# A change to a kernel

A Trainium2 kernel in Tile. Each change is traced through the code before it is run; then its result is given, and at the end why.

## The inputs

From the reference program:

~~~python
kernel_name = 'mk_xattn_seq_d2_seqx_r2_f949a3'
~~~

The reference program's inputs, by name, type and shape:

~~~text
x: float32 [8, 100, 640]
ctx_2048: float32 [8, 722, 1024]
fside_S_0: float32 [100]
L0_xattn_Wq: float32 [640, 640]
L0_xattn_Wk: float32 [640, 1024]
L0_xattn_Wv: float32 [640, 1024]
L0_xattn_Wk_ip: float32 [640, 1024]
L0_xattn_Wv_ip: float32 [640, 1024]
L0_xattn_Wo: float32 [640, 640]
L0_xattn_bo: float32 [640]
L1_xattn_Wq: float32 [640, 640]
L1_xattn_Wk: float32 [1024, 640]
L1_xattn_Wv: float32 [1024, 640]
L1_xattn_Wk_ip: float32 [1024, 640]
L1_xattn_Wv_ip: float32 [1024, 640]
L1_xattn_Wout: float32 [640, 640]
L1_xattn_bout: float32 [640]
~~~

## The kernel

This version passes the check below. Parts that the changes do not touch are left out, as marked.

~~~python
import math
from contextlib import ExitStack
import concourse.bass as bass
import concourse.tile as tile
from concourse import mybir
from concourse.masks import make_identity
from concourse._compat import with_exitstack
F32 = mybir.dt.float32
AF = mybir.ActivationFunctionType
ALU = mybir.AluOpType
AX = mybir.AxisListType
P = 128
B = 8
S = 100
C = 640
CC = 1024
NT = 77
NI = 645
NL = NI - 5 * P
NK = NI + NT
SA = 64
KA = 512
KB = NK - KA
H = 20
D = C // H
NC_ = C // P
NCC = CC // P
NTAIL = NL + NT
SCALE = 1.0 / math.sqrt(D)
SEM_SCALE = 0.5
NU = 2 * B
HC = C // 2
HK = NCC // 2
NB = 5
BLOCKS = [(j * P, (j + 1) * P if j < NB - 1 else NI) for j in range(NB)]
NX = NI - (NB - 1) * P
BIG = [(0, 256), (256, 512), (512, NI)]
PAIRS = [(2 * i, 2 * i + 1) for i in range(NU // 2 - 1)]
GROUPS = [list(p) for p in PAIRS] + [[NU - 2], [NU - 1]]
# ... lines 40 to 57 left out
):
    nc = tc.nc
    PSUM = bass.MemoryType.PSUM
    const = ctx.enter_context(tc.tile_pool(name="const", bufs=1))
    wpool = ctx.enter_context(tc.tile_pool(name="w", bufs=1))
    cpool = ctx.enter_context(tc.tile_pool(name="ctx", bufs=2))
    dram = ctx.enter_context(tc.tile_pool(name="scratch", bufs=1, space=bass.MemoryType.DRAM))
    kt_d = [[dram.tile([P, B * NT], F32, tag=f"kt{l}_{c}", name=f"kt_d{l}_{c}") for c in range(NC_)] for l in range(2)]
    vt_d = [dram.tile([B * NT, C], F32, tag=f"vt{l}", name=f"vt_d{l}") for l in range(2)]
    vl_d = [dram.tile([B * NL, C], F32, tag=f"vl{l}", name=f"vl_d{l}") for l in range(2)]
    x1_d = [dram.tile([P, 2, NC_, S], F32, tag=f"x1_{g}", name=f"x1_d{g}") for g in range(B // 2)]
    q_d = [
        [dram.tile([P, 2, NC_, S], F32, tag=f"q{l}_{g}", name=f"q_d{l}_{g}") for g in range(B // 2)] for l in range(2)
    ]
    k_d = [dram.tile([P, NC_, NI], F32, tag=f"k_{u}", name=f"k_d{u}") for u in range(NU)]
    v_d = [dram.tile([NB * P, C], F32, tag=f"v_{u}", name=f"v_d{u}") for u in range(NU)]
    g_d = [dram.tile([NT, NI], F32, tag=f"g_{b}", name=f"g_d{b}") for b in range(B)]
    ident = const.tile([P, P], F32, tag="ident", name="ident")
    make_identity(nc, ident)
    bias_sb = const.tile([P, 2, NC_], F32, tag="bias", name="bias_sb")
    mask_sb = const.tile([S, 2], F32, tag="mask", name="mask_sb")
    nc.vector.memset(mask_sb[:, 0:1], 1.0)
    W = {}
    def load_quarters(kind, src, n):
        rows = src.rearrange("(k p) n -> p k n", p=P)
        for i in range(2):
            for j in range(2):
                load_quarter(kind, rows, n, i, j)
    def load_quarter(kind, rows, n, i, j):
        t = wpool.tile([P, HK, n], F32, tag=f"w{kind}{i}{j}", name=f"w{kind}{i}{j}")
        nc.sync.dma_start(t, rows[:, HK * i : HK * (i + 1), n * j : n * (j + 1)])
        W[kind, f"b{i + 1}{j + 1}"] = t
    def weight_sums(kind, n, engines):
        b11, b12, b21, b22 = (W[kind, f"b{x}"] for x in ("11", "12", "21", "22"))
        t2, t3, t4 = (wpool.tile([P, HK, n], F32, tag=f"w{kind}t{x}", name=f"w{kind}t{x}") for x in (2, 3, 4))
        W[kind, "t1"], W[kind, "t2"], W[kind, "t3"], W[kind, "t4"] = b12, t2, t3, t4
        first, then = engines
        first.tensor_tensor(t3, b22, b12, ALU.subtract)
        first.tensor_tensor(t2, t3, b11, ALU.add)
        then.tensor_tensor(b12, b12, b11, ALU.subtract)
        then.tensor_tensor(t4, b21, t2, ALU.subtract)
    def load_wv(src):
        load_quarters("v", src, HC)
    def load_wk(src):
        load_quarters("k", src, 2 * P)
        W["k", 4] = wpool.tile([P, NCC, P], F32, tag="wk4", name="wk4")
        nc.sync.dma_start(W["k", 4], src.rearrange("(k p) n -> p k n", p=P)[:, :, 4 * P :])
    def load_x(us, n0, n1):
        t = cpool.tile([P, 2, NCC, NX], F32, tag="x", name=f"x_{us[0]}_{n0}")
        for i, u in enumerate(us):
            nc.sync.dma_start(t[:, i, :, : n1 - n0], ip_t[u % B].rearrange("k p n -> p k n")[:, :, n0:n1])
        return t
    def product_ps(name):
        return pj[0].tile([P, 512], F32, tag="pj", name=name)
# ... lines 112 to 114 left out
        ps = {}
        n = c11.free_size()
        def flat(which):
            a = ps[which][:, :n]
            return a if len(c11.shape) == 2 else a.rearrange("p (r n) -> p r n", r=c11.shape[1])
        def first():
            ps["a"] = product_ps(f"{name}_a")
            product(ps["a"], 1, False)
            nc.scalar.copy(c11, flat("a"))
        def sixth():
            ps["b"] = product_ps(f"{name}_b")
            product(ps["b"], 6, False)
            nc.vector.tensor_tensor(c12, flat("b"), c11, ALU.add)
        def second():
            product(ps["a"], 2, True)
            nc.scalar.copy(c11, flat("a"))
        def seventh():
            ps["c"] = product_ps(f"{name}_c")
            product(ps["c"], 7, False)
            nc.vector.tensor_tensor(c21, flat("c"), c12, ALU.add)
        def fifth():
            ps["d"] = product_ps(f"{name}_d")
            product(ps["d"], 5, False)
            nc.vector.tensor_tensor(c22, flat("d"), c21, ALU.add)
        def fourth():
            ps["e"] = product_ps(f"{name}_e")
            product(ps["e"], 4, False)
            nc.vector.tensor_tensor(c21, flat("e"), c21, ALU.add)
        def third():
            product(ps["d"], 3, True)
            nc.vector.tensor_tensor(c12, flat("d"), c12, ALU.add)
        return [first, sixth, second, seventh, fifth, fourth, third]
    WHICH = {1: "b11", 2: "b21", 3: "b22", 4: "t4", 5: "t1", 6: "t2", 7: "t3"}
    def token_sums(a11, a12, a21, a22, s1, s2, s3, s4):
        nc.vector.tensor_tensor(s1, a21, a22, ALU.add)
        nc.vector.tensor_tensor(s2, s1, a11, ALU.subtract)
        nc.gpsimd.tensor_tensor(s3, a11, a21, ALU.subtract)
        nc.gpsimd.tensor_tensor(s4, a12, s2, ALU.subtract)
        return {1: a11, 2: a12, 3: s4, 4: a22, 5: s1, 6: s2, 7: s3}
    TH = B * NT // 2
    TR = TH - 2 * P
    with ExitStack() as es:
        fp = es.enter_context(tc.tile_pool(name="first", bufs=1))
        pj.append(es.enter_context(tc.tile_pool(name="ps_first", bufs=8, space=PSUM)))
        xt = fp.tile([P, B, NC_, S], F32, tag="x", name="xt")
        wq0 = []
        nc.sync.dma_start(xt[:, :4], x_t[:, :4])
        for k in range(NC_):
            t = fp.tile([P, C], F32, tag="wq", name=f"wq0_{k}", bufs=NC_)
# ... lines 164 to 166 left out
        text = fp.tile([P, NCC, B * NT], F32, tag="text", name="text")
# ... lines 168 to 173 left out
        left_sb = fp.tile([P, NCC, B * NL], F32, tag="left", name="left_sb")
# ... lines 175 to 177 left out
        for c in range(NC_):
            t = fp.tile([P, B * S], F32, tag="q", name=f"q0_{c}", bufs=2)
# ... lines 180 to 194 left out
        st = fp.tile([P, 4, HK, TH], F32, tag="s", name="s_text")
# ... lines 196 to 199 left out
        def text_k(l):
            t = fp.tile([P, 2, 512], F32, tag="ev", name=f"kt4_{l}", bufs=2)
# ... lines 202 to 210 left out
            for r in range(2):
                t = fp.tile([P, 2, 2, C // 2], F32, tag="evs", name=f"kt_{l}_{r}", bufs=2)
                def product(ps, which, go_on, r=r):
                    for k in range(HK):
                        nc.tensor.matmul(
                            ps[:, :TH], lhsT=W["k", WHICH[which]][:, k, r * P : (r + 1) * P],
                            rhs=sums[which][:, k, :],
                            start=(k == 0 and not go_on), stop=(k == HK - 1), skip_group_check=True,
                        )
# ... lines 220 to 227 left out
        def text_v(l):
            t = fp.tile([P, 2, 512], F32, tag="ev", name=f"vtr_{l}", bufs=2)
# ... lines 230 to 245 left out
        def text_v_blocks(l):
            for r in range(2):
                t = fp.tile([P, 2, 2, HC], F32, tag="evs", name=f"vt_{l}_{r}", bufs=2)
                def product(ps, which, go_on, r=r):
                    for k in range(HK):
                        nc.tensor.matmul(
                            ps[:, :HC], lhsT=sums[which][:, k, r * P : (r + 1) * P], rhs=W["v", WHICH[which]][:, k, :],
                            start=(k == 0 and not go_on), stop=(k == HK - 1), skip_group_check=True,
                        )
                for f in seven(f"psvt_{l}_{r}", product, tuple(t[:, h, m] for h in range(2) for m in range(2))):
                    f()
                for h in range(2):
                    nc.gpsimd.dma_start(
                        vt_d[l][h * TH + r * P : h * TH + (r + 1) * P, :].rearrange("r (m n) -> r m n", m=2), t[:, h]
                    )
        wl = {}
        def load_left(l):
            for k in range(NCC):
                wl[l, k] = fp.tile([P, C], F32, tag="wl", name=f"wl_{l}_{k}", bufs=NCC)
                nc.sync.dma_start(wl[l, k], wvi[l][k * P : (k + 1) * P, :])
        def left_v(l):
            ps = product_ps(f"psvl_{l}")
            for k in range(NCC):
                for m in range(2):
                    nc.tensor.matmul(
                        ps[64 * m : 64 * m + B * NL, :HC], lhsT=left_sb[:, k, :],
                        rhs=wl[l, k][:, m * HC : (m + 1) * HC],
                        start=(k == 0), stop=(k == NCC - 1),
                    )
            t = fp.tile([P, HC], F32, tag="evl", name=f"vl_{l}", bufs=1)
            for m in range(2):
                rows = slice(64 * m, 64 * m + B * NL)
                nc.scalar.copy(t[rows], ps[rows, :HC])
                nc.gpsimd.dma_start(vl_d[l][:, m * HC : (m + 1) * HC], t[rows])
        def sums_of(kind):
            weight_sums(kind, {"v": HC, "k": 2 * P}[kind], (nc.vector, nc.gpsimd))
        with tc.manual_schedule(engines={mybir.EngineType.PE}):
            sums_of("k")
            text_k(0)
            load_wk(wkt[1])
            text_v(0)
            sums_of("v")
            load_left(0)
            text_v_blocks(0)
            load_wv(wvt[1])
            sums_of("k")
            text_k(1)
            load_wk(wki[0])
            left_v(0)
            text_v(1)
            sums_of("v")
            load_left(1)
            text_v_blocks(1)
            load_wv(wvi[0])
            sums_of("k")
            sums_of("v")
            left_v(1)
    ps_sc = ctx.enter_context(tc.tile_pool(name="ps_sc", bufs=1, space=PSUM))
    ps_pt = ctx.enter_context(tc.tile_pool(name="ps_pt", bufs=2, space=PSUM))
    pj[0] = ctx.enter_context(tc.tile_pool(name="ps_pj", bufs=2, space=PSUM))
    spool = ctx.enter_context(tc.tile_pool(name="sums", bufs=1))
    opool = ctx.enter_context(tc.tile_pool(name="made", bufs=2))
    kpool = ctx.enter_context(tc.tile_pool(name="k", bufs=2))
    vpool = ctx.enter_context(tc.tile_pool(name="v", bufs=2))
    tpool = ctx.enter_context(tc.tile_pool(name="tail", bufs=2))
    ppool = ctx.enter_context(tc.tile_pool(name="p", bufs=2))
    stat = ctx.enter_context(tc.tile_pool(name="stat", bufs=3))
    one = ctx.enter_context(tc.tile_pool(name="one", bufs=1))
    ks, vs, qs_, vts, sems, texts, kt5 = {}, {}, {}, {}, {}, {}, {}
    group_of = {u: (g, us.index(u)) for g, us in enumerate(GROUPS) for u in us}
    hsg, resg = {}, {}
    def load_q(u):
        l, b = divmod(u, B)
        t = tpool.tile([P, NC_, S], F32, tag="q", name=f"q_{u}")
        nc.sync.dma_start(t, q_d[l][b // 2][:, b % 2])
        qs_[u] = t
    def load_vt(u):
        l, b = divmod(u, B)
        t = tpool.tile([NTAIL, C], F32, tag="vt", name=f"vt_{u}")
        nc.sync.dma_start(t[:NL], vl_d[l][b * NL : (b + 1) * NL, :])
        nc.sync.dma_start(t[NL:], vt_d[l][b * NT : (b + 1) * NT, :])
        vts[u] = t
    def load_k(u, c):
        l, b = divmod(u, B)
        t = kpool.tile([P, NK], F32, tag="k", name=f"k_{u}_{c}")
        if u < LAST or c < 2:
            nc.sync.dma_start(t[:, :NI], k_d[u][:, c, :])
        nc.sync.dma_start(t[:, NI:], kt_d[l][c][:, b * NT : (b + 1) * NT])
        ks[u, c] = t
    def load_v(u, c):
        t = vpool.tile([P, NB, P], F32, tag="v", name=f"v_{u}_{c}")
        nc.sync.dma_start(t, v_d[u].rearrange("(j p) n -> p j n", p=P)[:, :, c * P : (c + 1) * P])
        vs[u, c] = t
    def load_sem(u):
        b = u % B
        t = one.tile([P, NC_, NT], F32, tag="kt5", name=f"kt5_{u}")
        for c in range(NC_):
            nc.sync.dma_start(t[:, c, :], kt_d[1][c][:, b * NT : (b + 1) * NT])
        kt5[u] = t
    def load_g(u):
        t = one.tile([NT, NI], F32, tag="g", name=f"g_{u}")
        nc.sync.dma_start(t, g_d[u % B])
        texts[u] = t
    def load_res(g):
        us = GROUPS[g]
        l, b = divmod(us[0], B)
        t = one.tile([P, 2, NC_, S], F32, tag="res", name=f"res_{g}")
        n = len(us)
        if l == 0:
            nc.sync.dma_start(t[:, :n], x_t[:, b : b + n])
        else:
            nc.sync.dma_start(t[:, :n], x1_d[b // 2][:, b % 2 : b % 2 + n])
        resg[g] = t
    def pair_tasks(us):
        l = us[0] // B
        tasks, xs = [], {}
        if l:
            text = {}
            def load_text():
                text[0] = one.tile([P, NCC, 2 * NT], F32, tag="textt", name=f"textt_{us[0]}")
                b = us[0] % B
                nc.sync.dma_start(text[0], text_t.rearrange("k p n -> p k n")[:, :, b * NT : (b + 2) * NT])
            tasks.append((0.0, load_text))
        for j, (n0, n1) in enumerate(BLOCKS):
            n = n1 - n0
            sums, vo, ko = {}, {}, {}
            def begin(j=j, n=n, sums=sums, vo=vo, ko=ko):
                if j == 0:
                    xs[0] = load_x(us, *BLOCKS[0])
                if j + 1 < NB:
                    xs[j + 1] = load_x(us, *BLOCKS[j + 1])
                x = xs[j][:, :, :, :n]
                t = spool.tile([P, 4, HK, NX], F32, tag="s", name=f"s_{us[0]}_{j}")
                a11, a12, a21, a22 = (x[:, i, HK * h : HK * (h + 1)] for i in range(2) for h in range(2))
                sums.update(token_sums(a11, a12, a21, a22, *(t[:, i, :, :n] for i in range(4))))
                vo[0] = opool.tile([P, 2, C], F32, tag="vo", name=f"vo_{us[0]}_{j}")
                ko[0] = opool.tile([P, 2, NC_, NX], F32, tag="ko", name=f"ko_{us[0]}_{j}")
            def last_k(j=j, n=n, ko=ko):
                ps = product_ps(f"psk4_{us[0]}_{j}")
                for k in range(NCC):
                    nc.tensor.matmul(
                        ps[:, : 2 * n], lhsT=W["k", 4][:, k, :], rhs=xs[j][:, :, k, :n],
                        start=(k == 0), stop=(k == NCC - 1),
                    )
                nc.scalar.copy(ko[0][:, :, 4, :n], ps[:, : 2 * n].rearrange("p (i n) -> p i n", i=2))
            def text_by_image(i, j=j, n0=n0, n=n):
                ps = product_ps(f"psg_{us[i]}_{j}")
                for k in range(NCC):
                    nc.tensor.matmul(
                        ps[:NT, :n], lhsT=text[0][:, k, i * NT : (i + 1) * NT], rhs=xs[j][:, i, k, :n],
                        start=(k == 0), stop=(k == NCC - 1),
                    )
                t = one.tile([NT, NX], F32, tag="gst", name=f"gst_{us[i]}_{j}", bufs=2)
                nc.scalar.copy(t[:, :n], ps[:NT, :n])
                nc.gpsimd.dma_start(g_d[us[i] % B][:, n0 : n0 + n], t[:, :n])
            def v_product(ps, which, go_on, sums=sums):
                for k in range(HK):
                    nc.tensor.matmul(
                        ps[:, :HC], lhsT=sums[which][:, k, :P], rhs=W["v", WHICH[which]][:, k, :],
                        start=(k == 0 and not go_on), stop=(k == HK - 1), skip_group_check=True,
                    )
            def k_product(ps, which, go_on, sums=sums, n=n):
                for r in range(2):
                    for k in range(HK):
                        nc.tensor.matmul(
                            ps[:, r * n : (r + 1) * n],
                            lhsT=W["k", WHICH[which]][:, k, r * P : (r + 1) * P], rhs=sums[which][:, k, :],
                            start=(r == 0 and k == 0 and not go_on), stop=(k == HK - 1), skip_group_check=True,
                        )
            def v_step(i, j=j, vo=vo, made={}, v_product=v_product):
                if i == 0:
                    o = vo[0]
                    made[j] = seven(
                        f"psv_{us[0]}_{j}", v_product, (o[:, 0, :HC], o[:, 0, HC:], o[:, 1, :HC], o[:, 1, HC:])
                    )
                made[j][i]()
                if i == 6:
                    for h, u in enumerate(us):
                        nc.gpsimd.dma_start(v_d[u][j * P : (j + 1) * P, :], vo[0][:, h])
            def k_step(i, j=j, n0=n0, n=n, ko=ko, made={}, k_product=k_product):
                if i == 0:
                    o = ko[0]
                    made[j] = seven(
                        f"psk_{us[0]}_{j}", k_product,
                        tuple(o[:, h, 2 * m : 2 * m + 2, :n] for h in range(2) for m in range(2)),
                    )
                made[j][i]()
                if i == 6:
                    for h, u in enumerate(us):
                        nc.gpsimd.dma_start(k_d[u][:, :, n0 : n0 + n], ko[0][:, h, :, :n])
            tasks.append((0.0, begin))
            tasks.append((3.6, last_k))
            if l:
                tasks += [(1.8, lambda i=i, f=text_by_image: f(i)) for i in range(2)]
            steps = [
                [(2.15, lambda i=i, f=v_step: f(i)) for i in range(7)],
                [(1.8, lambda i=i, f=k_step: f(i)) for i in range(7)],
            ]
            tasks += steps[1] + steps[0] if us[0] == 0 and j == 0 else steps[0] + steps[1]
        return tasks
    def big_block(u, m):
        n0, n1 = BIG[m]
        if m < 2:
            t = cpool.tile([P, NCC, 2 * NX], F32, tag="x", name=f"x_{u}_{n0}")
        else:
            t = spool.tile([P, NCC, 2 * NX], F32, tag="s", name=f"x_{u}_{n0}")
        nc.sync.dma_start(t[:, :, : n1 - n0], ip_t[u % B].rearrange("k p n -> p k n")[:, :, n0:n1])
        return t
    def plain_product(dst, n, lhs, rhs, name):
        ps = product_ps(name)
        m = dst.shape[0]
        for k in range(NCC):
            nc.tensor.matmul(ps[:m, :n], lhsT=lhs(k), rhs=rhs(k), start=(k == 0), stop=(k == NCC - 1))
        nc.scalar.copy(dst, ps[:m, :n])
    def wk_plain(c):
        def w(k):
            if c == 4:
                return W["k", 4][:, k]
            return W["k", f"b{k // HK + 1}{c // 2 + 1}"][:, k % HK, c % 2 * P : (c % 2 + 1) * P]
        return w
    def single_tasks(u):
        tasks, xs, text = [], {}, {}
        def begin():
            b = u % B
            for m in range(3):
                xs[m] = big_block(u, m)
            text[0] = one.tile([P, NCC, 2 * NT], F32, tag="textt", name=f"textt_{u}")
            nc.sync.dma_start(text[0][:, :, :NT], text_t.rearrange("k p n -> p k n")[:, :, b * NT : (b + 1) * NT])
        def k_one(c, m):
            n0, n1 = BIG[m]
            t = opool.tile([P, 256], F32, tag="ko", name=f"ko1_{u}_{c}_{m}")
            plain_product(t[:, : n1 - n0], n1 - n0, wk_plain(c), lambda k: xs[m][:, k, : n1 - n0], f"psk1_{u}_{c}_{m}")
            nc.gpsimd.dma_start(k_d[u][:, c, n0:n1], t[:, : n1 - n0])
        def v_one(j, h):
            t = opool.tile([P, HC], F32, tag="vo", name=f"vo1_{u}_{j}_{h}")
            at = j % 2 * P
            plain_product(
                t, HC, lambda k: xs[j // 2][:, k, at : at + P],
                lambda k: W["v", f"b{k // HK + 1}{h + 1}"][:, k % HK], f"psv1_{u}_{j}_{h}",
            )
            nc.gpsimd.dma_start(v_d[u][j * P : (j + 1) * P, h * HC : (h + 1) * HC], t)
        def text_one(m):
            n0, n1 = BIG[m]
            t = one.tile([NT, 2 * NX], F32, tag="gst", name=f"gst_{u}_{m}", bufs=2)
            plain_product(
                t[:, : n1 - n0], n1 - n0, lambda k: text[0][:, k, :NT], lambda k: xs[m][:, k, : n1 - n0],
                f"psg_{u}_{m}",
            )
            nc.gpsimd.dma_start(g_d[u % B][:, n0:n1], t[:, : n1 - n0])
        tasks.append((0.0, begin))
        for m in range(3):
            n = BIG[m][1] - BIG[m][0]
            tasks += [(0.0137 * n, lambda c=c, m=m: k_one(c, m)) for c in range(NC_)]
            tasks.append((0.0137 * n, lambda m=m: text_one(m)))
            tasks += [(4.3, lambda j=j, h=h: v_one(j, h)) for j in range(2 * m, min(2 * m + 2, NB)) for h in range(2)]
        return tasks
    LAST = NU - 1
    def last_tasks():
        u, b = LAST, LAST % B
        xs, wv, text = {}, {}, {}
        def begin():
            for m in range(3):
                xs[m] = big_block(u, m)
            text[0] = one.tile([P, NCC, 2 * NT], F32, tag="textt", name=f"textt_{u}")
            nc.sync.dma_start(text[0][:, :, :NT], text_t.rearrange("k p n -> p k n")[:, :, b * NT : (b + 1) * NT])
            for c, (tag, n) in enumerate((("wvt2", HC), ("wvt3", HC), ("wvt4", HC), ("wkt2", 2 * P), ("wkt3", 2 * P))):
                t = wpool.tile([P, HK, n], F32, tag=tag, name=f"wvl_{c}")
                t = t[:, :, : 2 * P].rearrange("p a (b n) -> p a b n", b=2)
                src = wvi[1].rearrange("(a b p) n -> p a b n", p=P, b=2)
                for a in range(HK):
                    nc.sync.dma_start(t[:, a], src[:, a, :, c * P : (c + 1) * P])
                wv[c] = t
        def text_one(m):
            n0, n1 = BIG[m]
            t = one.tile([NT, 2 * NX], F32, tag="gst", name=f"gst_{u}_{m}", bufs=2)
            plain_product(
                t[:, : n1 - n0], n1 - n0, lambda k: text[0][:, k, :NT], lambda k: xs[m][:, k, : n1 - n0],
                f"psg_{u}_{m}",
            )
            nc.gpsimd.dma_start(g_d[b][:, n0:n1], t[:, : n1 - n0])
        def k_one(c, m):
            n0, n1 = BIG[m]
            n = n1 - n0
            if c < 2:
                dst = opool.tile([P, 256], F32, tag="ko", name=f"ko1_{u}_{c}_{m}")[:, :n]
            else:
                if m == 0:
                    load_k(u, c)
                dst = ks[u, c][:, n0:n1]
            plain_product(dst, n, wk_plain(c), lambda k: xs[m][:, k, :n], f"psk1_{u}_{c}_{m}")
            if c < 2:
                nc.gpsimd.dma_start(k_d[u][:, c, n0:n1], dst)
        def v_one(c, j):
            if c < 2:
                dst = opool.tile([P, P], F32, tag="vo", name=f"vo1_{u}_{c}_{j}")
            else:
                if j == 0:
                    vs[u, c] = vpool.tile([P, NB, P], F32, tag="v", name=f"v_{u}_{c}")
                dst = vs[u, c][:, j, :]
            at = j % 2 * P
            plain_product(
                dst, P, lambda k: xs[j // 2][:, k, at : at + P], lambda k: wv[c][:, k // 2, k % 2], f"psv1_{u}_{c}_{j}"
            )
            if c < 2:
                nc.gpsimd.dma_start(v_d[u][j * P : (j + 1) * P, c * P : (c + 1) * P], dst)
        n = [b - a for a, b in BIG]
        return (
            [(0.0, begin)] + [(0.0137 * n[m], lambda m=m: text_one(m)) for m in range(3)],
            [[(0.0137 * n[m], lambda c=c, m=m: k_one(c, m)) for m in range(3)] for c in range(NC_)],
            [[(1.8, lambda c=c, j=j: v_one(c, j)) for j in range(NB)] for c in range(NC_)],
        )
    sem_state = {}
    def sem_logits(u):
        ps = ps_pt.tile([P, 512], F32, tag="pt", name=f"psm1_{u}")
        for c in range(NC_):
            nc.tensor.matmul(
                ps[:S, :NT], lhsT=qs_[u][:, c, :], rhs=kt5[u][:, c, :], start=(c == 0), stop=(c == NC_ - 1)
            )
        st = stat.tile([S, 3], F32, tag="sst", name=f"sst_{u}", bufs=2)
        tp = one.tile([S, NT], F32, tag="tp", name=f"tp_{u}")
        nc.vector.tensor_reduce(st[:, 0:1], ps[:S, :NT], AX.X, ALU.max, negate=True)
        nc.scalar.activation(tp, ps[:S, :NT], AF.Exp, bias=st[:, 0:1], accum_out=st[:, 1:2])
        nc.vector.reciprocal(st[:, 2:3], st[:, 1:2])
        nc.vector.tensor_scalar(tp, tp, st[:, 2:3], None, ALU.mult)
        sem_state[u] = tp
    def sem_transpose(u):
        ps = ps_pt.tile([P, 512], F32, tag="pt", name=f"psm2_{u}")
        nc.tensor.transpose(ps[:NT, :S], sem_state[u], ident[:S, :S])
        tpt = one.tile([NT, S], F32, tag="tpt", name=f"tpt_{u}")
        nc.scalar.copy(tpt, ps[:NT, :S])
        sem_state[u] = tpt
    def sem_scores(u, g):
        if g == 0:
            sems[u] = tpool.tile([S, NI], F32, tag="sem", name=f"sem_{u}")
        n0, n1 = ((0, 323), (323, NI))[g]
        ps = ps_pt.tile([P, 512], F32, tag="pt", name=f"psm4_{u}_{g}")
        nc.tensor.matmul(ps[:S, : n1 - n0], lhsT=sem_state[u], rhs=texts[u][:, n0:n1], start=True, stop=True)
        nc.scalar.activation(sems[u][:, n0:n1], ps[:S, : n1 - n0], AF.Copy, scale=SEM_SCALE * SCALE)
    wos, qst = {}, {}
    def load_wo(kind, src, g):
        for c in range(NC_):
            t = wpool.tile([P, NC_, P], F32, tag="wo", name=f"{kind}_{g}_{c}", bufs=2)
            nc.sync.dma_start(t, src.rearrange("(k p) n -> p k n", p=P)[:, :, c * P : (c + 1) * P])
            wos[kind, g, c] = t
    def out_piece(g, c):
        us = GROUPS[g]
        l, n = us[0] // B, len(us)
        res, cols = resg[g], len(us) * S
        ps = ps_pt.tile([P, 512], F32, tag="pt", name=f"pso_{g}_{c}")
        for k in range(NC_):
            nc.tensor.matmul(
                ps[:, :cols], lhsT=wos["o", g, c][:, k, :], rhs=hsg[g][:, :n, k, :],
                start=(k == 0), stop=(k == NC_ - 1),
            )
        r = res[:, :n, c, :]
        nc.vector.scalar_tensor_tensor(
            r, ps[:, :cols].rearrange("p (b s) -> p b s", s=S), bias_sb[:, l, c : c + 1], r, ALU.add, ALU.add
        )
        if l:
            b = us[0] % B
            nc.gpsimd.dma_start(out.rearrange("b p c s -> p b c s")[:, b : b + n, c, :], r)
        elif c == NC_ - 1:
            nc.gpsimd.dma_start(x1_d[g], res)
    def q_piece(g, c):
        if c == 0:
            qst[g] = one.tile([P, 2, NC_, S], F32, tag="qst", name=f"qst_{g}")
        ps = ps_pt.tile([P, 512], F32, tag="pt", name=f"psq1_{g}_{c}")
        for k in range(NC_):
            nc.tensor.matmul(
                ps[:, : 2 * S], lhsT=wos["q", g, c][:, k, :], rhs=resg[g][:, :, k, :],
                start=(k == 0), stop=(k == NC_ - 1),
            )
        nc.scalar.activation(
            qst[g][:, :, c, :], ps[:, : 2 * S].rearrange("p (b s) -> p b s", s=S), AF.Copy, scale=SCALE
        )
        if c == NC_ - 1:
            nc.gpsimd.dma_start(q_d[1][g], qst[g])
    last_w, last_ps = {}, []
    def last_out_weights():
        for i, (tag, n) in enumerate((("wv00", HC), ("wv10", HC), ("wv11", HC))):
            t = wpool.tile([P, HK, n], F32, tag=tag, name=f"wol_{i}").rearrange("p a n -> p (a n)")
            for h in range(2):
                c = 2 * i + h
                if c < NC_:
                    w = t[:, h * C : (h + 1) * C].rearrange("p (k n) -> p k n", k=NC_)
                    nc.sync.dma_start(w, wo[1].rearrange("(k p) n -> p k n", p=P)[:, :, c * P : (c + 1) * P])
                    last_w[c] = w
        r = resg[len(GROUPS) - 1][:, 0]
        nc.gpsimd.tensor_tensor(r, r, bias_sb[:, 1].unsqueeze(2).to_broadcast([P, NC_, S]), ALU.add)
    def last_out(ks_):
        for k in ks_:
            for c in range(NC_):
                nc.tensor.matmul(
                    last_ps[0][:, c * S : (c + 1) * S], lhsT=last_w[c][:, k, :], rhs=hsg[len(GROUPS) - 1][:, 0, k, :],
                    start=(k == 0 and c == 0), stop=(k == NC_ - 1), skip_group_check=True,
                )
    def last_out_begin():
        last_ps.append(product_ps("pso_last"))
        last_out(range(NC_ - 1))
    def last_out_end():
        last_out([NC_ - 1])
        r = resg[len(GROUPS) - 1][:, 0].rearrange("p c s -> p (c s)")
        nc.vector.tensor_tensor(r, last_ps[0][:, : NC_ * S], r, ALU.add)
        nc.sync.dma_start(out[B - 1], resg[len(GROUPS) - 1][:, 0])
    pr, stats, sct = {}, {}, {}
    def scores(u, c, part):
        k0, k1 = ((0, KA), (KA, NK))[part]
        if part == 0:
            pr[u, c] = ppool.tile([S, 4, NK], F32, tag="p", name=f"p_{u}_{c}")
            stats[u, c] = stat.tile([S, 14, 4], F32, tag="st", name=f"st_{u}_{c}")
        sc = ps_sc.tile([P, 4, 512], F32, tag="sc", name=f"sc_{u}_{c}_{part}")
        for i in range(4):
            rows = slice(32 * i, 32 * i + 32)
            nc.tensor.matmul(
                sc[:S, i, : k1 - k0], lhsT=qs_[u][rows, c, :], rhs=ks[u, c][rows, k0:k1], start=True, stop=True
            )
        p, st, l = pr[u, c], stats[u, c], u // B
        n = min(k1, NI) - k0
        if l == 0:
            nc.vector.tensor_reduce(st[:, part, :], sc[:S, :, :n], AX.X, ALU.max, negate=True)
        for i in range(4):
            if l == 0:
                img, sign = sc[:S, i, :n], 1.0
            else:
                img, sign = p[:, i, k0 : k0 + n], -1.0
                nc.vector.tensor_tensor_reduce(
                    out=img, in0=sc[:S, i, :n], in1=sems[u][:, k0 : k0 + n], scale=-1.0, scalar=3.0e38,
                    op0=ALU.add, op1=ALU.min, accum_out=st[:, part, i : i + 1],
                )
            nc.scalar.activation(
                p[:, i, k0 : k0 + n], img, AF.Exp, bias=st[:, part, i : i + 1], scale=sign,
                accum_out=st[:, 3 + part, i : i + 1],
            )
        if part == 0:
            return
        nc.vector.tensor_reduce(st[:, 2, :], sc[:S, :, n:KB], AX.X, ALU.max, negate=True)
        for i in range(4):
            nc.scalar.activation(
                p[:, i, NI:], sc[:S, i, n:KB], AF.Exp, bias=st[:, 2, i : i + 1], accum_out=st[:, 5, i : i + 1]
            )
        lo, f, rz, mul = st[:, 6, :], st[:, 7:9, :], st[:, 9:11, :], st[:, 11:13, :]
        nc.vector.tensor_tensor(lo, st[:, 0, :], st[:, 1, :], ALU.min)
        nc.vector.tensor_tensor(f, lo.unsqueeze(1).to_broadcast([S, 2, 4]), st[:, 0:2, :], ALU.subtract)
        nc.scalar.activation(f, f, AF.Exp)
        nc.vector.tensor_tensor(st[:, 3:5, :], st[:, 3:5, :], f, ALU.mult)
        nc.vector.tensor_tensor(st[:, 4, :], st[:, 3, :], st[:, 4, :], ALU.add)
        nc.vector.reciprocal(rz, st[:, 4:6, :])
        nc.vector.scalar_tensor_tensor(
            mul, f, mask_sb[:, l : l + 1], rz[:, 0:1, :].to_broadcast([S, 2, 4]), ALU.mult, ALU.mult
        )
        for i in range(4):
            nc.scalar.activation(p[:, i, :KA], p[:, i, :KA], AF.Copy, scale=mul[:, 0, i : i + 1])
        nc.vector.tensor_tensor(
            p[:, :, KA:NI], p[:, :, KA:NI], mul[:, 1, :].unsqueeze(2).to_broadcast([S, 4, NI - KA]), ALU.mult
        )
        nc.vector.tensor_tensor(
            p[:, :, NI:], p[:, :, NI:], rz[:, 1, :].unsqueeze(2).to_broadcast([S, 4, NT]), ALU.mult
        )
    pts = {}
    def transposes(u, c, j):
        if j == 0:
            pts[u, c] = one.tile([P, 6, 4, S], F32, tag="pt", name=f"pt_{u}_{c}")
        pt, p = pts[u, c], pr[u, c]
        parts = ((0, SA), (SA, S))
        ps = [ps_pt.tile([P, 2, 4, SA], F32, tag="pt", name=f"pspt_{u}_{c}_{j}_{h}") for h in range(2)]
        for jj in range(2):
            rows = P if j + jj < 5 else NTAIL
            for i in range(4):
                for h, (q0, q1) in enumerate(parts):
                    nc.tensor.transpose(
                        ps[h][:rows, jj, i, : q1 - q0], p[q0:q1, i, (j + jj) * P : (j + jj) * P + rows],
                        ident[q0:q1, q0:q1],
                    )
        for jj, n, rows in ((0, 2, P),) if j < 4 else ((0, 1, P), (1, 1, NTAIL)):
            for h, (q0, q1) in enumerate(parts):
                dst, src = pt[:rows, j + jj : j + jj + n, :, q0:q1], ps[h][:rows, jj : jj + n, :, : q1 - q0]
                if h:
                    nc.scalar.copy(dst, src)
                else:
                    nc.vector.tensor_copy(dst, src)
    def values(u, c):
        g, at = group_of[u]
        if c == 0 and at == 0:
            hsg[g] = one.tile([P, 2, NC_, S], F32, tag="hs", name=f"hs_{g}")
        pt = pts[u, c]
        ps = ps_pt.tile([P, 512], F32, tag="pt", name=f"pv_{u}_{c}")
        for j in range(6):
            for i in range(4):
                if j < 5:
                    lhs = vs[u, c][:, j, i * D : (i + 1) * D]
                else:
                    lhs = vts[u][:, (4 * c + i) * D : (4 * c + i + 1) * D]
                rows = P if j < 5 else NTAIL
                nc.tensor.matmul(
                    ps[32 * i : 32 * i + 32, :S], lhsT=lhs, rhs=pt[:rows, j, i, :],
                    start=(j == 0), stop=(j == 5),
                )
        nc.vector.tensor_copy(hsg[g][:, at, c, :], ps[:, :S])
    AHEAD = 1.2
    def second_weights(kind):
        (load_wv if kind == "v" else load_wk)({"v": wvi, "k": wki}[kind][1])
        weight_sums(kind, {"v": HC, "k": 2 * P}[kind], (nc.gpsimd, nc.gpsimd))
    def production():
        plan = []
        for i in range(1, len(PAIRS)):
            tasks = pair_tasks(PAIRS[i])
            if i == B // 2 - 1:
                at = max(n for n, (t, _) in enumerate(tasks) if t == 2.15) + 1
                tasks = tasks[:at] + [(0.0, lambda: second_weights("v"))] + tasks[at:]
                tasks.append((0.0, lambda: second_weights("k")))
            plan.append((10 * (i - 1) - AHEAD, 10 * i - AHEAD, tasks))
        def plain_weights():
            for kind, src, n in (("v", wvi[1], HC), ("k", wki[1], 2 * P)):
                load_quarter(kind, src.rearrange("(k p) n -> p k n", p=P), n, 0, 1)
        n = 5 * (NU - 4)
        plan.append((n - AHEAD, n + 10 - AHEAD, [(0.0, plain_weights)] + single_tasks(NU - 2)))
        g, k, v = last_tasks()
        n = 5 * LAST
        plan.append((n - 5 - AHEAD, n - AHEAD, g + k[0] + v[0]))
        plan.append((n - AHEAD, n + 0.5, k[1] + v[1]))
        plan += [
            (n + 0.5, n + 1.5, k[2]),
            (n + 1.5, n + 2.5, k[3]),
            (n + 2.5, n + 3.3, v[2]),
            (n + 3.3, n + 4.0, k[4]),
            (n + 4.0, n + 4.5, v[3]),
            (n + 4.5, n + 5.0, v[4]),
        ]
        timed = []
        for a, b, tasks in plan:
            total, done = sum(t for t, _ in tasks), 0.0
            for t, f in tasks:
                timed.append((a + (b - a) * done / total, f))
                done += t
        return timed
    def small_work(u, p):
        at = [[] for _ in range(4)]
        if NU > u + 1 >= B:
            w = u + 1
            if p == 3:
                at[2].append(lambda: sem_logits(w))
            if p == 4:
                at[0].append(lambda: sem_transpose(w))
                at[2].append(lambda: sem_scores(w, 0))
                at[3].append(lambda: sem_scores(w, 1))
        g = next((g for g, us in enumerate(GROUPS) if us[-1] == u - 1), None)
        if g is not None and p == 1:
            for i, c in enumerate(range(NC_)):
                at[min(i, 3)].append(lambda c=c: out_piece(g, c))
        if g is not None and g < B // 2 and p == 2:
            for i, c in enumerate(range(NC_)):
                at[min(i, 3)].append(lambda c=c: q_piece(g, c))
        return at
    def loads(u, p):
        g = next((g for g, us in enumerate(GROUPS) if us[-1] == u - 1), None)
        if p == 0:
            for i, us in enumerate(GROUPS):
                if us[-1] == u:
                    load_res(i)
            if g is not None:
                load_wo("o", wo[GROUPS[g][0] // B], g)
        if p == 1 and g is not None and g < B // 2:
            load_wo("q", wq[1], g)
        if p == 2 and u + 1 < NU:
            load_vt(u + 1)
            load_q(u + 1)
            if u + 1 >= B:
                load_sem(u + 1)
    def run(fs):
        for f in fs:
            f()
    with tc.manual_schedule(engines={mybir.EngineType.PE}):
        for _, f in pair_tasks(PAIRS[0]):
            f()
        load_q(0)
        load_vt(0)
        load_k(0, 0)
        todo = production()
        done = [0]
        def make(until):
            while done[0] < len(todo) and todo[done[0]][0] < until:
                todo[done[0]][1]()
                done[0] += 1
        make(0.0)
        last = None
        for u in range(NU):
            for p in range(NC_):
                n = NC_ * u + p
                at = small_work(u, p)
                loads(u, p)
                scores(u, p, 0)
                make(n + 0.12)
                run(at[0])
                make(n + 0.25)
                if last:
                    transposes(*last, 0)
                make(n + 0.37)
                run(at[1])
                make(n + 0.5)
                if p == 4 and NU > u + 1 >= B:
                    load_g(u + 1)
                if last:
                    transposes(*last, 2)
                scores(u, p, 1)
                make(n + 0.62)
                run(at[2])
                make(n + 0.75)
                if u < LAST or p < 2:
                    load_v(u, p)
                nu, np_ = (u, p + 1) if p < 4 else (u + 1, 0)
                if nu < LAST or nu == LAST and np_ < 2:
                    load_k(nu, np_)
                if last:
                    transposes(*last, 4)
                make(n + 0.87)
                run(at[3])
                make(n + 1)
                if last:
                    values(*last)
                last = (u, p)
                if n == NC_ * NU - 2:
                    last_out_weights()
        last_out_begin()
        for j in range(0, 6, 2):
            transposes(*last, j)
        values(*last)
        last_out_end()
def kernel(
    x, ctx_2048, fside_S_0,
    L0_xattn_Wq, L0_xattn_Wk, L0_xattn_Wv, L0_xattn_Wk_ip, L0_xattn_Wv_ip, L0_xattn_Wo, L0_xattn_bo,
    L1_xattn_Wq, L1_xattn_Wk, L1_xattn_Wv, L1_xattn_Wk_ip, L1_xattn_Wv_ip, L1_xattn_Wout, L1_xattn_bout,
):
# ... lines 878 to 883 left out
    def given(name, a):
        a = np.ascontiguousarray(a)
        arrays[name] = a
        return nc.dram_tensor(name, a.shape, mybir.dt.from_np(a.dtype), kind="ExternalInput").ap()
# ... lines 888 to 904 left out
    ):
        w.append([given(f"{name}0", np.asarray(first).T), given(f"{name}1", np.asarray(second))])
    out = nc.dram_tensor("out_0", (B, P, NC_, S), F32, kind="ExternalOutput").ap()
    with tile.TileContext(nc) as tc:
        two_layer_xattn(tc, x_t, ip_t, text_t, left_t, text_n, mask, bias, *w, out)
    r = run_bass_kernel_spmd(nc, [arrays], core_ids=[0])
    got = r.results[0]["out_0"]
    return np.ascontiguousarray(got.transpose(0, 3, 2, 1).reshape(B, S, C))
~~~

## The check

Each version is built for the chip and then run in the instruction-level simulator with its race detector on. The run must end, and the outputs must be finite and agree with the reference within bounds. A version can fail by a data race, a semaphore race, a deadlock, NaN or inf, wrong values, a read of memory that it has not written, or a refusal by the build. The simulator fills memory that was never written with NaN and refuses most reads of bytes that still belong to an earlier tile. Tile gives a tile its slot at its first write; tiles of one tag take their slots in the order in which the code first writes them, while other ready work may be reordered; a deadlock over slots is found when the kernel is built.

## Change 1, to the kernel above

~~~diff
--- before.py
+++ after.py
@@ -18,7 +18,6 @@
 NI = 645
 NL = NI - 5 * P
 NK = NI + NT
-SA = 64
 KA = 512
 KB = NK - KA
 H = 20
@@ -298,7 +297,6 @@
             text_v_blocks(1)
             load_wv(wvi[0])
             sums_of("k")
-            sums_of("v")
             left_v(1)
     ps_sc = ctx.enter_context(tc.tile_pool(name="ps_sc", bufs=1, space=PSUM))
     ps_pt = ctx.enter_context(tc.tile_pool(name="ps_pt", bufs=2, space=PSUM))
@@ -328,7 +326,7 @@
     def load_k(u, c):
         l, b = divmod(u, B)
         t = kpool.tile([P, NK], F32, tag="k", name=f"k_{u}_{c}")
-        if u < LAST or c < 2:
+        if u < LAST or c < 3:
             nc.sync.dma_start(t[:, :NI], k_d[u][:, c, :])
         nc.sync.dma_start(t[:, NI:], kt_d[l][c][:, b * NT : (b + 1) * NT])
         ks[u, c] = t
@@ -441,7 +439,11 @@
                 [(2.15, lambda i=i, f=v_step: f(i)) for i in range(7)],
                 [(1.8, lambda i=i, f=k_step: f(i)) for i in range(7)],
             ]
-            tasks += steps[1] + steps[0] if us[0] == 0 and j == 0 else steps[0] + steps[1]
+            if us[0] == 0 and j == 0:
+                v_sums = (0.0, lambda: weight_sums("v", HC, (nc.vector, nc.gpsimd)))
+                tasks += steps[1][:4] + [v_sums] + steps[1][4:] + steps[0]
+            else:
+                tasks += steps[0] + steps[1]
         return tasks
     def big_block(u, m):
         n0, n1 = BIG[m]
@@ -526,17 +528,17 @@
         def k_one(c, m):
             n0, n1 = BIG[m]
             n = n1 - n0
-            if c < 2:
+            if c < 3:
                 dst = opool.tile([P, 256], F32, tag="ko", name=f"ko1_{u}_{c}_{m}")[:, :n]
             else:
                 if m == 0:
                     load_k(u, c)
                 dst = ks[u, c][:, n0:n1]
             plain_product(dst, n, wk_plain(c), lambda k: xs[m][:, k, :n], f"psk1_{u}_{c}_{m}")
-            if c < 2:
+            if c < 3:
                 nc.gpsimd.dma_start(k_d[u][:, c, n0:n1], dst)
         def v_one(c, j):
-            if c < 2:
+            if c < 3:
                 dst = opool.tile([P, P], F32, tag="vo", name=f"vo1_{u}_{c}_{j}")
             else:
                 if j == 0:
@@ -546,7 +548,7 @@
             plain_product(
                 dst, P, lambda k: xs[j // 2][:, k, at : at + P], lambda k: wv[c][:, k // 2, k % 2], f"psv1_{u}_{c}_{j}"
             )
-            if c < 2:
+            if c < 3:
                 nc.gpsimd.dma_start(v_d[u][j * P : (j + 1) * P, c * P : (c + 1) * P], dst)
         n = [b - a for a, b in BIG]
         return (
@@ -704,25 +706,18 @@
     pts = {}
     def transposes(u, c, j):
         if j == 0:
-            pts[u, c] = one.tile([P, 6, 4, S], F32, tag="pt", name=f"pt_{u}_{c}")
-        pt, p = pts[u, c], pr[u, c]
-        parts = ((0, SA), (SA, S))
-        ps = [ps_pt.tile([P, 2, 4, SA], F32, tag="pt", name=f"pspt_{u}_{c}_{j}_{h}") for h in range(2)]
-        for jj in range(2):
-            rows = P if j + jj < 5 else NTAIL
-            for i in range(4):
-                for h, (q0, q1) in enumerate(parts):
-                    nc.tensor.transpose(
-                        ps[h][:rows, jj, i, : q1 - q0], p[q0:q1, i, (j + jj) * P : (j + jj) * P + rows],
-                        ident[q0:q1, q0:q1],
-                    )
-        for jj, n, rows in ((0, 2, P),) if j < 4 else ((0, 1, P), (1, 1, NTAIL)):
-            for h, (q0, q1) in enumerate(parts):
-                dst, src = pt[:rows, j + jj : j + jj + n, :, q0:q1], ps[h][:rows, jj : jj + n, :, : q1 - q0]
-                if h:
-                    nc.scalar.copy(dst, src)
-                else:
-                    nc.vector.tensor_copy(dst, src)
+            pts[u, c] = one.tile([P, 6, 4 * S], F32, tag="pt", name=f"pt_{u}_{c}")
+        rows = P if j < 5 else NTAIL
+        ps = ps_pt.tile([P, 512], F32, tag="pt", name=f"pspt_{u}_{c}_{j}")
+        for i in range(4):
+            nc.tensor.transpose(
+                ps[:rows, i * S : (i + 1) * S], pr[u, c][:, i, j * P : j * P + rows], ident[:S, :S]
+            )
+        dst, src = pts[u, c][:rows, j, :], ps[:rows, : 4 * S]
+        if j % 3 == 2:
+            nc.scalar.copy(dst, src)
+        else:
+            nc.vector.tensor_copy(dst, src)
     def values(u, c):
         g, at = group_of[u]
         if c == 0 and at == 0:
@@ -737,7 +732,7 @@
                     lhs = vts[u][:, (4 * c + i) * D : (4 * c + i + 1) * D]
                 rows = P if j < 5 else NTAIL
                 nc.tensor.matmul(
-                    ps[32 * i : 32 * i + 32, :S], lhsT=lhs, rhs=pt[:rows, j, i, :],
+                    ps[32 * i : 32 * i + 32, :S], lhsT=lhs, rhs=pt[:rows, j, i * S : (i + 1) * S],
                     start=(j == 0), stop=(j == 5),
                 )
         nc.vector.tensor_copy(hsg[g][:, at, c, :], ps[:, :S])
@@ -761,40 +756,58 @@
         plan.append((n - AHEAD, n + 10 - AHEAD, [(0.0, plain_weights)] + single_tasks(NU - 2)))
         g, k, v = last_tasks()
         n = 5 * LAST
-        plan.append((n - 5 - AHEAD, n - AHEAD, g + k[0] + v[0]))
-        plan.append((n - AHEAD, n + 0.5, k[1] + v[1]))
+        plan.append((n - 5 - AHEAD, n - 1, g + k[0] + v[0] + k[1] + v[1]))
+        plan.append((n - 1, n + 1, k[2] + v[2]))
         plan += [
-            (n + 0.5, n + 1.5, k[2]),
-            (n + 1.5, n + 2.5, k[3]),
-            (n + 2.5, n + 3.3, v[2]),
-            (n + 3.3, n + 4.0, k[4]),
-            (n + 4.0, n + 4.5, v[3]),
-            (n + 4.5, n + 5.0, v[4]),
+            (n + 1.65, n + 2.65, k[3]),
+            (n + 2.65, n + 3.4, k[4]),
+            (n + 3.4, n + 4.3, v[3]),
+            (n + 4.3, n + 5, v[4]),
         ]
-        timed = []
-        for a, b, tasks in plan:
-            total, done = sum(t for t, _ in tasks), 0.0
-            for t, f in tasks:
-                timed.append((a + (b - a) * done / total, f))
-                done += t
-        return timed
+        return [(at, f) for a, b, tasks in plan for at, f in spread(a, b, tasks)]
+    def spread(a, b, tasks):
+        parts = [(max(a, n), min(b, n + 1)) for n in range(math.floor(a), math.ceil(b))]
+        own = [(hi - lo) * (5.3 + small_time(math.floor(lo))) for lo, hi in parts]
+        total = sum(t for t, _ in tasks)
+        level = (total + sum(own)) / (b - a)
+        while True:
+            room = [max(0.0, level * (hi - lo) - o) for (lo, hi), o in zip(parts, own)]
+            if sum(room) <= total * 1.001:
+                break
+            level *= 0.999
+        placed, done, i, before = [], 0.0, 0, 0.0
+        scale = sum(room) / total
+        for t, f in tasks:
+            at = done * scale
+            while i < len(parts) - 1 and at >= before + room[i]:
+                before += room[i]
+                i += 1
+            lo, hi = parts[i]
+            placed.append((lo + (hi - lo) * min(1.0, (at - before) / max(room[i], 1e-9)), f))
+            done += t
+        return placed
+    def small_time(n):
+        if not 0 <= n < NC_ * NU:
+            return 0.0
+        u, p = divmod(n, NC_)
+        return sum(t for fs in small_work(u, p) for t, _ in fs)
     def small_work(u, p):
         at = [[] for _ in range(4)]
         if NU > u + 1 >= B:
             w = u + 1
             if p == 3:
-                at[2].append(lambda: sem_logits(w))
+                at[2].append((0.9, lambda: sem_logits(w)))
             if p == 4:
-                at[0].append(lambda: sem_transpose(w))
-                at[2].append(lambda: sem_scores(w, 0))
-                at[3].append(lambda: sem_scores(w, 1))
+                at[0].append((0.2, lambda: sem_transpose(w)))
+                at[2].append((0.6, lambda: sem_scores(w, 0)))
+                at[3].append((0.6, lambda: sem_scores(w, 1)))
         g = next((g for g, us in enumerate(GROUPS) if us[-1] == u - 1), None)
         if g is not None and p == 1:
             for i, c in enumerate(range(NC_)):
-                at[min(i, 3)].append(lambda c=c: out_piece(g, c))
+                at[(0, 0, 1, 2, 3)[i]].append((0.85 * len(GROUPS[g]), lambda c=c: out_piece(g, c)))
         if g is not None and g < B // 2 and p == 2:
             for i, c in enumerate(range(NC_)):
-                at[min(i, 3)].append(lambda c=c: q_piece(g, c))
+                at[(0, 0, 1, 2, 3)[i]].append((1.7, lambda c=c: q_piece(g, c)))
         return at
     def loads(u, p):
         g = next((g for g, us in enumerate(GROUPS) if us[-1] == u - 1), None)
@@ -811,9 +824,6 @@
             load_q(u + 1)
             if u + 1 >= B:
                 load_sem(u + 1)
-    def run(fs):
-        for f in fs:
-            f()
     with tc.manual_schedule(engines={mybir.EngineType.PE}):
         for _, f in pair_tasks(PAIRS[0]):
             f()
@@ -826,6 +836,11 @@
             while done[0] < len(todo) and todo[done[0]][0] < until:
                 todo[done[0]][1]()
                 done[0] += 1
+        def between(n, a, b, small):
+            for i, (_, f) in enumerate(small):
+                make(n + a + (b - a) * (i + 1) / (len(small) + 1))
+                f()
+            make(n + b)
         make(0.0)
         last = None
         for u in range(NU):
@@ -834,39 +849,34 @@
                 at = small_work(u, p)
                 loads(u, p)
                 scores(u, p, 0)
-                make(n + 0.12)
-                run(at[0])
-                make(n + 0.25)
+                between(n, 0.0, 0.4, at[0])
                 if last:
                     transposes(*last, 0)
-                make(n + 0.37)
-                run(at[1])
-                make(n + 0.5)
+                    transposes(*last, 1)
+                between(n, 0.4, 0.6, at[1])
                 if p == 4 and NU > u + 1 >= B:
                     load_g(u + 1)
                 if last:
                     transposes(*last, 2)
+                    transposes(*last, 3)
                 scores(u, p, 1)
-                make(n + 0.62)
-                run(at[2])
-                make(n + 0.75)
-                if u < LAST or p < 2:
+                between(n, 0.6, 0.85, at[2])
+                if u < LAST or p < 3:
                     load_v(u, p)
                 nu, np_ = (u, p + 1) if p < 4 else (u + 1, 0)
-                if nu < LAST or nu == LAST and np_ < 2:
+                if nu < LAST or nu == LAST and np_ < 3:
                     load_k(nu, np_)
                 if last:
                     transposes(*last, 4)
-                make(n + 0.87)
-                run(at[3])
-                make(n + 1)
+                    transposes(*last, 5)
+                between(n, 0.85, 1.0, at[3])
                 if last:
                     values(*last)
                 last = (u, p)
                 if n == NC_ * NU - 2:
                     last_out_weights()
         last_out_begin()
-        for j in range(0, 6, 2):
+        for j in range(6):
             transposes(*last, j)
         values(*last)
         last_out_end()
~~~

### Trace

1. The diff, in order.
   - `SA` goes. It served only the split transposes.
   - `sums_of("v")` leaves the first phase. A `v_sums` task enters `pair_tasks` for pair 0, block 0 (tags `wvt2..4`, in place on `b12`).
   - `load_k`, `k_one`, `v_one` and the two loop conditions move the unit-15 boundary from `c < 2` to `c < 3` (tags `k`, `v`, `ko`, `vo`; DRAM `k_d[15]`, `v_d[15]`).
   - `transposes` does one block j per call: one `[P, 512]` bank, four transposes of 100 columns, one copy. `pts` becomes `[P, 6, 4 * S]` and `values` indexes it so.
   - `production` gets new windows, with `spread` and `small_time`. `small_work` holds (time, function) tuples and new positions.
   - `run` is replaced by `between`, and the main loop follows.

2. Names. Is anything removed still used, or used before it exists? Every printed `run(at[..])` is replaced, and `SA` appears only in removed lines of the printed code. `spread` and `small_time` are defined after `production`, but `todo = production()` runs later still. `small_time` unpacks `for t, _ in fs`, and every `append` now passes a pair. The lambdas are not called there. Names close.

3. `v_sums`. Task order for pair 0, block 0 is begin, last_k, k0..k3, `v_sums`, k4..k6, v0..v6. Could a v product read the old text weights? `v_product` looks up `W["v", WHICH[which]]` when called, and v0 comes after `v_sums`, which sets t1..t4. `load_wv(wvi[0])` ran earlier and set b11..b22. Nothing between the removed line and the new one reads v sums: `left_v(1)` reads `wl`, and k0..k3 read `W["k", ...]`. The old `wvt*` tiles had their last PE readers in `text_v_blocks(1)`, earlier in PE order, so their slots free. The `b12` overwrite on GpSimd follows t3's read on the Vector engine; Tile orders that overlap. Later blocks and pairs take `steps[0] + steps[1]` as before. Closed.

4. Transpose shapes. j=0: input `pr[:, i, 0:128]` is [100,128], output [128,100], identity [100,100]. j=4: columns 512..640. j=5: rows = NTAIL = 5+77 = 82, columns 640..722 = NK. Four outputs fill columns 0..399 of a 512-word bank, 1600 of 2048 bytes. Do four first flags in one bank harm each other? The Trainium skill's PSUM page says the first flag clears bits, not data, and that packed transposes in a bank are fine because nothing accumulates. The copy reads `[:rows, :400]`, all written. Outputs are fp32 and the copies go to Vector or Scalar, both able to read PSUM.

5. Consumer. `values` reads `pt[:rows, j, i * S : (i + 1) * S]` with rows 128 for j<5 and 82 for j=5, exactly what was copied. The main loop calls j=0,1 / 2,3 / 4,5, the end calls `range(6)`, so all six blocks precede `values`. `pts` keeps 2400 words per partition, so there is no growth.

6. Slots in `ps_pt` (two banks). Each call takes one bank and its copy frees it. Could PE stall for ever? The j=0 copy writes `pts` (one slot), which waits for `values` of the preceding step, issued at the end of the preceding iteration. `pr` has two slots; step n-2's transposes all ran in iteration n-1. PSUM total stays 4 + 2 + 2 = 8 banks. No cycle.

7. `spread` arithmetic. First plan: a=-1.2, b=8.8, parts (-1.2,-1), (-1,0), ..., (8,8.8). `small_time(-2)` gives 0. With all rooms positive, their sum equals total at once; if one is clipped, level shrinks by 0.1% until they meet. A part with zero room is skipped by the while, and the division is guarded. Can a task land at 80 and never run? v[4] has five tasks of 1.8 over 79.3..80, the last at 79.86; `make(80)` takes it.

8. Deadlines for pairs. Pair i ends by 10i-1.2. `load_g(2i)` comes in iteration 10i-1 after `make` to .6, and `load_k(2i,0)` after .85. Pair 1: 8.8 against 9.6 and 9.85. Unit 14: window 58.8..68.8, `load_g` at 69.6. Unit 15: text, k0, v0, k1, v1 end by 74; `load_g(15)` follows 74.6 and `load_k(15,0)` follows 74.85. All writes precede the loads in code order, so Tile sees the DRAM dependency.

9. Unit 15, c=2. k[2]+v[2] run in 74..76. `load_k(15,2)` comes in n=76 (u=15, p=1, np_=2) after .85; `load_v(15,2)` in n=77. k_d columns 0..256, 256..512, 512..645 and v_d rows j=0..4 are all stored by then. Closed.

10. Tag `k`, two slots. k[3] window 76.65..77.65: own is 0.35*(5.3+4.25)=3.34 and 0.65*5.3=3.45, total 8.84, rooms 2.13 and 6.71. Times are 76.65, 77.13, 77.47. So `load_k(15,3)` runs in n=76 during `between(n, 0.6, 0.85, ...)`, before `load_k(15,2)`. Is this reversed order a deadlock? Slot A held (15,0), finished at `scores(15,0,1)` in n=75; (15,3) takes A. Slot B holds (15,1), whose last reader `scores(15,1,1)` is issued before the 0.6 `between`; (15,2) takes B. Then `scores(15,2,*)` in n=77 reads B. k[4] starts at 77.65, after `scores(15,2,1)`, so (15,4) takes B while A serves (15,3) in n=78. k[3] is complete by 77.65, k[4] by 78.4 before n=79. No cycle.

11. Partial fill: `load_k(15,3)` writes columns 645..722 and `k_one` writes 0..645 in three pieces, so no unwritten byte is read by `scores`.

12. Tag `v`, two slots. (15,2) at 77.85 takes the slot of (15,0), freed by `values` at the end of n=76. (15,3) starts at 78.4, after `values(15,1)` at the end of n=77. (15,4) starts at 79.3, after `values(15,2)` at the end of n=78. `values(15,3)` at the end of n=79 finds v[3] done by 79.3; the final `values` finds v[4] done. Closed.

13. Small work. out pieces 0 and 1 now share `at[0]` at p=1; order 0..4 is kept, so the two `wo` slots rotate in code order. `hsg` was completed by `values(u-1,4)` at the end of p=0. q pieces at p=2 follow out piece 4 in `at[3]` of p=1. At p=4, `sem_transpose` is in `at[0]`, `load_g` precedes `at[2]`, and both `sem_scores` follow. The last group's weights still load at n=78 into `wv00`, `wv10`, `wv11`, last read by unit 14's `v_one` before 68.8.

14. Weighing. No step found a fault. The riskiest new access is the `k` tag in n=76, where column 3 is allocated before column 2. It closes because the window begins at 76.65, after `scores(u, p, 1)` has been issued. The residual risk is in scheduler behaviour and left-out lines. The forecast is a pass.

Verdict before the run: it passes the check (chance of passing: 88 in 100).

### Result

The version passed the check. It also gave the right result on a Trainium2 chip.

## Why change 1 passed

A near version read memory that it had not written, or went out of bounds:

~~~text
RuntimeError: Attempt to read data for sbuf tensor k_15_2_16038 (id: 902) accessed memory that's potentially conflicting with
  - k_15_1_15880 (line 328, id: 896)
~~~

From that version to this one:

~~~diff
--- before.py
+++ after.py
@@ -327,5 +327,5 @@
         l, b = divmod(u, B)
         t = kpool.tile([P, NK], F32, tag="k", name=f"k_{u}_{c}")
-        if u < LAST or c < 2:
+        if u < LAST or c < 3:
             nc.sync.dma_start(t[:, :NI], k_d[u][:, c, :])
         nc.sync.dma_start(t[:, NI:], kt_d[l][c][:, b * NT : (b + 1) * NT])
@@ -759,5 +759,10 @@
         plan.append((n - 5 - AHEAD, n - 1, g + k[0] + v[0] + k[1] + v[1]))
         plan.append((n - 1, n + 1, k[2] + v[2]))
-        plan += [(n + 1.5, n + 2.5, k[3]), (n + 2.5, n + 3.5, k[4]), (n + 3.5, n + 4.5, v[3]), (n + 4.5, n + 5, v[4])]
+        plan += [
+            (n + 1.65, n + 2.65, k[3]),
+            (n + 2.65, n + 3.4, k[4]),
+            (n + 3.4, n + 4.3, v[3]),
+            (n + 4.3, n + 5, v[4]),
+        ]
         return [(at, f) for a, b, tasks in plan for at, f in spread(a, b, tasks)]
     def spread(a, b, tasks):
@@ -872,5 +877,5 @@
                     last_out_weights()
         last_out_begin()
-        for j in range(0, 6, 2):
+        for j in range(6):
             transposes(*last, j)
         values(*last)
~~~

The change moves unit 15's column 2 from on-chip production to the DRAM route. `k_one` now sends it to `k_d` (`if c < 3:`), and the main loop loads it (`nu == LAST and np_ < 3`). For that, `load_k` must fetch all 722 columns of `k_15_2`: 645 through `if u < LAST or c < 3:` and the 77 text columns always.

The near version kept `c < 2` there. Its `load_k(15, 2)` wrote only columns 645..721, and nothing else filled 0..644, because `k_one` wrote its results to `ko` tiles and `k_d`. `scores(15, 2, 0)` then reads `ks[u, c][rows, 0:512]`. The message names a read of `k_15_2` over bytes that still belong to `k_15_1`. That fits tag `k` with two slots: `k_15_3` is written before `k_15_2`, so `k_15_2` likely takes the slot of `k_15_1`. Which scores matmul made the read is likely, not named.

The rule, that for most reads a tile's bytes must be written under that tile before they are read, comes from the check and the message. All image columns of column 2 are stored by 76, before the load after 76.85. The run on the chip was also right.

The trace in hindsight. Steps 9 to 11 decided it. Step 9 established that `k_d` is complete before the load, but took the load's full width for granted; it never quoted `if u < LAST or c < 3:`, the line the near version lacked. Step 11 made the coverage check only for column 3.

Step 8 is false: "Pair 1: 8.8 against 9.6 and 9.85". `load_g` needs `u + 1 >= B`, and pair 1 holds units 2 and 3, so no load at 9.6 exists; only 9.85 applies.

The recounted 2.13, 6.71, 77.13 and 77.47 in step 10 hold. Step 14 gives a wrong reason for the reversed order: "It closes because the window begins at 76.65". By step 10, `k_15_3` takes the slot that `scores(15, 0, 1)` freed in n=75, so it need not follow `scores(15, 1, 1)`. The near version began that window at 76.5, before `scores(15, 1, 1)` in the code, and it still built and ran as far as the faulty read. The pass settles the reversed `k` allocation of step 10 and the residual scheduler doubt of step 14.

To carry over. When a change moves a tile's producer from on-chip writes to a DRAM round trip, check that every branch holding the boundary moved together (store, load call and the load's own width), and that the loads cover every column later read.
